# A change to a kernel

A Trainium2 kernel in raw Bass. Each change is traced through the code before it is run; then its result is given, and at the end why.

## The inputs

From the reference program:

~~~python
kernel_name = 'mk_prb_d1_jaxref_r4_92c536'
~~~

The reference program's inputs, by name, type and shape:

~~~text
L0_attn_x: float32 [4, 1024, 256]
L0_attn_W_qkv: float32 [256, 768]
L0_attn_b_qkv: float32 [768]
L0_attn_W_out: float32 [256, 256]
L0_attn_b_out: float32 [256]
L0_ffn_w_gate: float32 [16, 256]
L0_ffn_w1_e: float32 [16, 128, 256]
L0_ffn_w3_e: float32 [16, 128, 256]
L0_ffn_w2_e: float32 [16, 256, 128]
L0_ffn_w1_s: float32 [256, 256]
L0_ffn_w3_s: float32 [256, 256]
L0_ffn_w2_s: float32 [256, 256]
~~~

## The kernel

This version passes the check below. Parts that the changes do not touch are left out, as marked.

~~~python
from contextlib import ExitStack
import numpy as np
import concourse.bass as bass
from concourse import mybir
F32 = mybir.dt.float32
BF16 = mybir.dt.bfloat16
I32, U32 = mybir.dt.int32, mybir.dt.uint32
ALU = mybir.AluOpType
ACT = mybir.ActivationFunctionType
AX = mybir.AxisListType
P = 128
B, T, C = 4, 1024, 256
N = B * T
H, D = 16, 16
NT = N // P
TPB = T // P
CC = C // P
E, F = 16, 128
# ... lines 19 to 24 stand in the diff
NG = B * H // HG
GR = HG * D
QH = T // 2
# ... lines 28 to 34 left out
def need(eng, sem, n):
    if isinstance(n, int) and n <= 0:
        return
    eng.wait_ge(sem, n)
def wait_alone(eng, sem, n, passed):
    eng.wait_ge(sem, n)
    eng.sem_inc(passed, 1)
class Chain:
    def __init__(self, eng, sem, passed=None):
        self.eng, self.sem, self.passed, self.base, self.n = eng, sem, passed, 0, 0
    def link(self, ins):
        self.n += 1
        ins.then_inc(self.sem, 1)
        self.follow(self.passed)
# ... lines 49 to 52 left out
    def follow(self, passed):
        if passed is None:
            self.eng.wait_ge(self.sem, self.base + self.n)
        else:
            wait_alone(self.eng, self.sem, self.base + self.n, passed)
# ... lines 58 to 61 left out
def steps(eng, n, per, total, work):
    deepest = max(lag for lag, _ in work)
    def round_(j, count=per):
        for s in range(count):
            for lag, part in work:
                k = j * per + s - lag
                if isinstance(k, int) and not 0 <= k < total:
                    continue
                part(k, (s - lag) % per, j + (s - lag) // per)
    round_(0)
    with eng.Fori(1, n) as j:
        round_(j)
    round_(n, deepest)
def stage_a(nc, x, w_qkvg, b_qkv, rope, s_q, s_k, s_v, s_xn, keep, first):
    W = 3 * C + E
    with ExitStack() as ctx:
        sb = lambda n, s, d=F32: ctx.enter_context(nc.sbuf_tensor(n, s, d))
        ps = lambda n, s: ctx.enter_context(nc.psum_tensor(n, s, F32))
        sem = lambda n: ctx.enter_context(nc.semaphore(n))
        xs = sb("xs", [P, NT, C])
# ... lines 82 to 88 left out
        ident = keep["ident"]
# ... lines 90 to 95 left out
        xn = sb("xn_a", [P, 4, C])
        xt = sb("xt_a", [P, 2, CC, P])
        qks = sb("qks", [P, 2, 2 * C])
        rc = sb("rc", [P, 2, 2 * C])
        rs = sb("rs", [P, 2, 2 * C])
        qr = sb("qr", [P, 2, 2 * C])
        r1 = sb("r1", [P, 2, 4, P])
        stg = sb("stg", [P, 2, 3, 4, 4 * P], BF16)
        vst = sb("vst", [P, 2, H, VW])
        lg = sb("lg", [P, NT, E])
        gb = {n: sb("g_" + n, sh) for n, sh in dict(
            ex=[P, TPB, E], sc=[P, TPB, E], hi=[P, TPB * G, 2], lo=[P, TPB * G, 2], m1=[P, TPB * G],
            m2=[P, TPB * G], gs=[P, TPB, G], gt=[P, TPB, G, G], ge=[P, TPB, G, G], lt4=[P, G, G],
            rank=[P, TPB, G], ok=[P, TPB, G], ms=[P, TPB, E], top=[P, TPB, 8], a=[P, TPB, PAD + E], bq=[P, TPB, PAD + E],
            c=[P, TPB, PAD + E], ex2=[P, TPB, PAD + E], cnt=[P, TPB], ws=[P, TPB],
            kth=[P, TOPK], mw=[P, TPB, TOPK, E]).items()}
        pT = [ps(f"pT{i}", [P, 512]) for i in range(2)]
# ... lines 113 to 121 left out
        xn_ok, xT_ok, xt_ok = sem("xn_ok"), sem("xT_ok"), sem("xt_ok")
# ... lines 123 to 125 left out
        st_out = [sem(f"st_out{i}") for i in range(2)]
        v_out = [sem(f"v_out{i}") for i in range(2)]
        xn_out = [sem(f"xn_out{i}") for i in range(4)]
        lg_ok, ex_ok, ex_used = sem("lg_ok"), sem("ex_ok"), sem("ex_used")
        sel_ok, mats_ok = sem("sel_ok"), sem("mats_ok")
        passed, passed_dve = sem("passed_a"), sem("passed_dve_a")
        block = ctx.enter_context(nc.Block())
        x_tiles = x.rearrange("b (n p) c -> b p n c", p=P)
        TURN, PROJ, ROT, BACK, SPLIT = 2, 3, 4, 6, 7
        @block.sync
        def _(sp):
            sp.dma_start(brow[:, 0:3 * C], b_qkv.rearrange("(a c) -> a c", a=1)).then_inc(b_in, 16)
            sp.dma_start(xs[:, 0:TPB, :], x_tiles[0]).then_inc(x_in[0], 16)
            sp.dma_start(wsb[:], w_qkvg.rearrange("(c p) n -> p c n", p=P)).then_inc(w_in, 16)
            for b in range(1, B):
                sp.dma_start(xs[:, b * TPB:(b + 1) * TPB, :], x_tiles[b]).then_inc(x_in[b], 16)
            sp.dma_start(ropesb[:], rope.rearrange("(n p) a d -> p n a d", p=P)).then_inc(c_in, 16)
# ... lines 143 to 145 left out
            def store_xn(k, t, b):
                sp.wait_ge(xn_ok, k + 1)
                sp.dma_start(s_xn[bass.ds(k * P, P), :], xn[:, t % 4, :]).then_inc(xn_out[t % 4], 16)
            def store_v(k, t, b):
                sp.wait_ge(vs_ok, k + 1)
                sp.dma_start(s_v[bass.ds(k * P, P), :, :], vst[:, t % 2, :, :]).then_inc(v_out[t % 2], 16)
# ... lines 152 to 170 left out
            steps(sp, B, TPB, NT, [(0, store_xn), (PROJ, store_v), (SPLIT, store_parts)])
            for i in range(2):
                sp.wait_ge(v_out[i], 16 * NT // 2)
            load_values(sp, s_v, first["vt"], 0, 0, first["v_in"])
            for i in range(2):
                sp.wait_ge(st_out[i], 12 * 16 * B)
                sp.wait_ge(xn_out[2 * i], 16 * NT // 4)
                sp.wait_ge(xn_out[2 * i + 1], 16 * NT // 4)
        @block.gpsimd
        def _(pool):
            own = Chain(pool, pool_own)
            own.link(nc.gpsimd.memset(ident[:], 0.0))
            nc.gpsimd.affine_select(out=ident[:], in_=ident[:], compare_op=ALU.not_equal, fill=1.0, base=0,
                                    pattern=[[-1, P]], channel_multiplier=1).then_inc(id_ok, 1)
# ... lines 185 to 187 left out
            below = keep["below"]
            own.link(nc.gpsimd.memset(below[:], 1.0))
            nc.gpsimd.affine_select(out=below[:], in_=below[:], compare_op=ALU.is_gt, fill=0.0, base=0,
                                    pattern=[[1, P]], channel_multiplier=-1).then_inc(mats_ok, 1)
            pool.wait_ge(mats_ok, 2)
            nc.gpsimd.memset(first["kt"][KR:KR + MR, :, :], 1.0).then_inc(mats_ok, 1)
            pool.wait_ge(mats_ok, 3)
            pool.wait_ge(c_in, 16)
            def sines(k, t, b):
                sl = t % 2
                pool.wait_ge(qks_ok, k + 1)
                need(pool, qr_ok, k - 1)
                src = qks[:, sl, :].rearrange("p (h d) -> p h d", d=D)
                dst = rs[:, sl, :].rearrange("p (h d) -> p h d", d=D)
# ... lines 202 to 205 left out
                nc.gpsimd.tensor_tensor(dst[:, :, hd:D], src[:, :, 0:hd],
                                        sn[:, :, hd:D].to_broadcast([P, 2 * H, hd]), ALU.mult).then_inc(rs_ok, 1)
                nc.gpsimd.tensor_tensor(rc[:, sl, :].rearrange("p (h d) -> p h d", d=D), src,
                                        ropesb[:, t, 0:1, :].to_broadcast([P, 2 * H, D]), ALU.mult).then_inc(rc_ok, 1)
            def part3(k, t, b):
                sl, hh, c0 = t % 2, t // 4, (t % 4) * P
# ... lines 212 to 216 left out
        def _(dve):
            own = Chain(dve, dve_own)
            v = nc.vector
            v.memset(brow[:, 3 * C:W], 0.0).then_inc(b0_ok, 1)
# ... lines 221 to 227 left out
            def spread(t0, t1):
                for t in range(t0, t1):
                    last = v.bn_aggr(mv[:, t, :], bnst[:, t, :])
# ... lines 231 to 241 left out
            for t in range(TPB):
                last = v.bn_stats(bnst[:, t, :], xs[:, t, :])
# ... lines 244 to 255 left out
            def other_stats(k, t, b):
                if not isinstance(k, int):
                    return
                if t < 6:
                    for n in range(TPB + 4 * t, TPB + 4 * t + 4):
                        dve.wait_ge(x_in[n // TPB], 16)
                        last = v.bn_stats(bnst[:, n, :], xs[:, n, :])
                    if t == 5:
                        last.then_inc(stats_ok, 1)
                if t == 6:
                    dve.wait_ge(stats_ok, 1)
                    for n in range(TPB, NT):
                        last = v.bn_aggr(mv[:, n, :], bnst[:, n, :])
                    last.then_inc(stats_ok, 1)
# ... lines 270 to 305 left out
        def _(act):
# ... lines 307 to 314 left out
            def root(k, t, b):
                if isinstance(k, int) and t == 6:
                    act.wait_ge(var_ok, 2)
                    nc.scalar.activation(std[:, TPB:NT], var[:, TPB:NT], ACT.Sqrt).then_inc(std_ok, 1)
            def turn(k, t, b):
                act.wait_ge(xT_ok, k + 1)
                need(act, vg_ok, k - 1)
                nc.scalar.activation(xt[:, t % 2, :, :], pT[t % 2][:, 0:C].rearrange("p (c n) -> p c n", c=CC),
                                     ACT.Copy).then_inc(xt_ok, 1)
# ... lines 324 to 353 left out
        def _(pe):
            pe.wait_ge(id_ok, 1)
            pe.wait_ge(ones_ok, 1)
            pe.wait_ge(w_in, 16)
            pe.wait_ge(b3_in, 48)
            def turn(k, t, b):
                pe.wait_ge(xn_ok, k + 1)
                need(pe, xt_ok, k - 1)
                for c in range(CC):
                    mm = pe.transpose(pT[t % 2][:, c * P:(c + 1) * P], xn[:, t % 4, c * P:(c + 1) * P], ident[:])
                mm.then_inc(xT_ok, 1)
            def project(k, t, b):
                pe.wait_ge(xt_ok, k + 1)
                need(pe, qks_ok, k - 1)
                pe.matmul(pQ[t % 2][:, :], ones3[:], bias3[:, 0:2 * C], start=True, stop=False)
                for c in range(CC):
                    mm = pe.matmul(pQ[t % 2][:, :], xt[:, t % 2, c, :], wsb[:, c, 0:2 * C],
                                   start=False, stop=(c == CC - 1))
                mm.then_inc(qk_ok, 1)
                need(pe, lg_ok, k - 1)
                pe.matmul(pV[t % 2][:, 0:C + E], ones3[:], bias3[:, 2 * C:W], start=True, stop=False)
                for c in range(CC):
                    mm = pe.matmul(pV[t % 2][:, 0:C + E], xt[:, t % 2, c, :], wsb[:, c, 2 * C:W],
                                   start=False, stop=(c == CC - 1))
                mm.then_inc(vg_ok, 1)
            def back(k, t, b):
                pe.wait_ge(qr_ok, k + 1)
                need(pe, r1_ok, k - 1)
                for blk in range(4):
                    mm = pe.transpose(pR[t % 2][:, blk * P:(blk + 1) * P], qr[:, t % 2, blk * P:(blk + 1) * P],
                                      ident[:])
                mm.then_inc(qrT_ok, 1)
            steps(pe, B, TPB, NT, [(BACK, back), (TURN, turn), (PROJ, project)])
ROOT_LINKS, ROUTE_LINKS = 5, 42
PAD = 8
def route(nc, dve, own, gb, keep, b, piece, ex_ok, ex_used, sel_ok, passed):
# ... lines 390 to 393 left out
    rows = bass.ds(b * TPB, TPB)
# ... lines 395 to 417 left out
    if piece == 3:
# ... lines 419 to 423 left out
        for t in range(TPB):
            last = v.max(gb["top"][:, t, :], gb["ms"][:, t, :])
# ... lines 426 to 432 left out
    if piece == 5:
# ... lines 434 to 437 left out
        v.tensor_copy(keep["sel"][:, rows, :], gb["a"][:, :, PAD:]).then_inc(sel_ok, 1)
# ... lines 439 to 457 left out
QUADS = 16
# ... lines 459 to 463 left out
def halve(nc, own, a, width):
# ... lines 465 to 476 stand in the diff
    g.tensor_copy(plan["filled"][:], plan["ifull"][:]).then_inc(counters_ok, 1)
def plan_counts(nc, own, plan, keep, counters_ok, nt_ok):
    full = [P, E, NT]
    own.eng.wait_ge(counters_ok, 1)
    own.link(nc.vector.tensor_tensor(plan["full"][:], keep["tot"][:].unsqueeze(2).to_broadcast(full),
                                     plan["filled"][:].unsqueeze(1).to_broadcast(full), ALU.is_gt))
    nc.vector.tensor_reduce(plan["nt"][:], plan["full"][:], AX.X, ALU.add).then_inc(nt_ok, 1)
def plan_offsets(nc, own, plan, nt_ok, sums_ok):
    g = nc.gpsimd
    wait_alone(own.eng, nt_ok, 1, own.passed)
# ... lines 487 to 500 left out
    own.link(g.tensor_copy(keep["where"][:].rearrange("p (n k) -> p n k", k=TOPK), plan["prod"][:, :, :, 0]))
def plan_tiles(nc, own, plan, sums_ok, eid_ok):
# ... lines 503 to 507 left out
    nc.vector.tensor_scalar(plan["eidc"][:], plan["eidf"][:], float(E - 1), None, ALU.min).then_inc(eid_ok, 1)
Q_RUNS = [(0, 1, 3), (1, 1, 2), (2, 1, 1)]
K_RUNS = [(0, 3, 1), (0, 2, 1), (0, 1, 1)]
def load_operands(eng, s_q, s_k, qt, kt, gi, done):
    for src, dst, runs in ((s_q[0], qt[:, 0, :, :], Q_RUNS), (s_q[1], qt[:, 1, :, :], Q_RUNS), (s_k, kt, K_RUNS)):
        row = 0
        for part, count, rep in runs:
            heads = bass.ds(gi % 4 * HG, HG)
            parts = src[bass.ds(gi // 4, 1), part:part + count, :, heads, :].rearrange("b a d h t -> (b a) d (h t)")
            if rep > 1:
                parts = parts.to_broadcast([rep, D, parts.shape[2]])
            end = row + count * rep * D
            eng.dma_start(dst[row:end], parts).then_inc(done, 16)
            row = end
# ... lines 522 to 528 stand in the diff
        qt = [first["qt"], sb("qt1", [P, 2, HG, QH], BF16)]
        kt = [first["kt"], sb("kt1", [P, HG, T], BF16)]
        vt = [first["vt"], sb("vt1", [P, KC, HG * VW])]
# ... lines 532 to 540 left out
        ident = keep["ident"]
# ... lines 542 to 545 left out
        qk_in = [first["qk_in"], sem("qk_in1")]
        v_in = [first["v_in"], sem("v_in1")]
# ... lines 548 to 551 left out
        mrow_in = [sem(f"mrow_in{i}") for i in range(2)]
        osb_ok, rec_ok = sem("osb_ok"), sem("rec_ok")
# ... lines 554 to 569 stand in the diff
            more = {2: ["out"], 10: ["out"], ROWS1: ["rows"], ROWS0: ["rows"]}.get(k, [])
            return tasks + more
        FIRST = AHEAD + 1
        FIRST_ROWS = 18
        before = [sum(len(uses(i)) for i in range(k)) for k in range(QUADS + 1)]
        PER = before[QUADS]
        def place(g, k, i):
            return FIRST + g * PER + before[k] + i
        @block.sync
        def _(sp):
            def load(buf, gi):
                load_operands(sp, s_q, s_k, qt[buf], kt[buf], gi, qk_in[buf])
            def load_v(buf, j, gg):
                load_values(sp, s_v, vt[buf], j, gg, v_in[buf])
            def rows(use, half, buf):
                sp.wait_ge(mx_free, use + 1)
                sp.dma_start(qt[buf][KR:KR + MR, half, :, :], mrow[:, half, :]).then_inc(mrow_in[half], 16)
            def store(use, half, j, gg):
                sp.wait_ge(mx_free, use + 1)
                dst = s_o[bass.ds((j // 2) * T + half * QH, QH), bass.ds((j % 2) * 2 * GR + gg * GR, GR)]
                sp.dma_start(dst.rearrange("(n p) c -> p n c", p=P),
                             on[:, half, :, :, :].rearrange("p n h d -> p n (h d)")).then_inc(o_out[half], 16)
# ... lines 592 to 611 left out
            def weights(g):
                w_in = keep["w_in"]
                if g == 0:
# ... lines 615 to 618 left out
                    sp.dma_start(keep["w13"][:], w13.rearrange("(c p) e n -> p c e n", p=P)).then_inc(w_in, 16)
                    return
                sp.dma_start(keep["w2"][:], w2).then_inc(w_in, 16)
                sp.dma_start(keep["w_out"][:], w_out.rearrange("(c p) n -> p c n", p=P)).then_inc(w_in, 16)
                sp.dma_start(keep["b_out"][:], b_out.rearrange("(a c) -> a c", a=1).to_broadcast([P, C]))\
                    .then_inc(w_in, 16)
# ... lines 625 to 631 stand in the diff
            sp.wait_ge(mrow_in[0], 16 * (NG + 1))
            sp.wait_ge(eid_in, 32)
        @block.gpsimd
        def _(pool):
            own = Chain(pool, pool_own, passed)
            own.link(nc.gpsimd.memset(identb[:], 0.0))
            nc.gpsimd.affine_select(out=identb[:], in_=identb[:], compare_op=ALU.not_equal, fill=1.0, base=0,
                                    pattern=[[-1, P]], channel_multiplier=1).then_inc(id_ok, 1)
            wait_alone(pool, id_ok, 1, passed)
            nc.gpsimd.memset(kt[1][KR:KR + MR, :, :], 1.0).then_inc(row1_ok, 1)
# ... lines 642 to 648 stand in the diff
                own.link(nc.gpsimd.tensor_scalar(mp[:, half, 0, :], mx[:, half, :], -1.0, 0.0, ALU.mult, ALU.add))
                own.link(nc.gpsimd.tensor_tensor(mrest[:], mx[:, half, :], mp[:, half, 0, :], ALU.add))
# ... lines 651 to 653 left out
            def send(n, sl, uses):
                if not (isinstance(uses, int) and uses == 0):
# ... lines 656 to 667 stand in the diff
                for gg in range(2):
                    g = j * 2 + gg
                    for half in (1, 0):
                        i = gg * 2 + 1 - half
                        split(2 * g + 2 - half, half, place(g, SWITCH - 1 if half else SWITCH + 7, 1))
                        if not isinstance(j, int):
                            send(4 * j + i, i % 2, 2 * j + i // 2)
                        elif i == 0:
# ... lines 676 to 682 stand in the diff
            rounds(pool, NG // 2, body)
            for i in range(2):
                wait_alone(pool, plan_out[i], 64 * NT // 2, passed)
        @block.scalar
        def _(act):
            def body(j):
                for gg in range(2):
                    g = j * 2 + gg
                    for k in range(QUADS):
                        q = g * QUADS + k
                        need(act, pv_ok, q - 1)
                        for i in range(4):
                            act.wait_ge(st_ok, q * 4 + i + 1)
                            nc.scalar.activation(pr[:, (k % 2) * 4 + i, :], pst[i % 2][:, :], ACT.Exp, scale=SCALE)\
                                .then_inc(exp_ok, 1)
                            if k % 8 == 1 and i == 1:
                                u = 2 * g + k // 8 - 1
                                if not (isinstance(u, int) and u < 0):
                                    take_o(u, (k // 8 + 1) % 2)
            def take_o(u, half):
                act.wait_ge(pv_ok, 8 * (u + 1))
                nc.scalar.activation(osb[:, :], po[half][:, :], ACT.Copy).then_inc(osb_ok, 1)
            act.wait_ge(pre_ok, 1)
            nc.scalar.activation(keep["tot"][:], pst[1][:, 0:E], ACT.Copy).then_inc(keep_ok, 1)
            act.wait_ge(pre_ok, 2)
            nc.scalar.activation(keep["pre"][:].rearrange("p n e -> p (n e)"), po[1][:, :], ACT.Copy)\
                .then_inc(keep_ok, 1)
            act.wait_ge(po_ok, 1)
            rounds(act, NG // 2, body)
            take_o(2 * NG - 1, 1)
        @block.vector
        def _(dve):
# ... lines 715 to 719 left out
            def maxrows(use, slot, half, sent):
                dve.wait_ge(mx_full, use + 1)
                need(dve, mrow_in[half], 16 * sent)
                nc.vector.tensor_copy(mrow[:, half, :], pm[slot][0:48, 0, 0:P]).then_inc(mx_free, 1)
            def normalise(use, slot, half, u, outs):
                dve.wait_ge(mx_full, use + 1)
                o = pm[slot][:, 0, :].rearrange("p (m w) -> p m w", w=32)
                nc.vector.reciprocal(rec[:].unsqueeze(2), o[:, :, D:VW]).then_inc(rec_ok, 1)
                dve.wait_ge(rec_ok, u + 1)
                need(dve, o_out[half], outs * 16)
                nc.vector.tensor_tensor(on[:, half, :, :, :].rearrange("p n h d -> p (n h) d"), o[:, :, 0:D],
                                        rec[:].unsqueeze(2).to_broadcast([P, 16, D]), ALU.mult).then_inc(mx_free, 1)
            planned = Chain(dve, plan_dve)
# ... lines 733 to 741 left out
            def body(j):
                for gg in range(2):
                    g = j * 2 + gg
                    for k in range(QUADS):
# ... lines 746 to 749 left out
                        for i, what in enumerate(uses(k)):
                            use = place(g, k, i)
                            slot = (FIRST + before[k] + i) % 2
# ... lines 753 to 768 left out
        def _(pe):
# ... lines 770 to 827 left out
            def body(j):
                for gg in range(2):
                    g = j * 2 + gg
                    for k in range(QUADS):
# ... lines 832 to 844 left out
                        slots = [(FIRST + before[k] + i) % 2 for i in range(len(us))]
# ... lines 846 to 870 left out
            end = FIRST + NG * PER
            turn_out(end % 2, end, 2 * NG - 1)
BUF_D, EARLY = 8, 4
def load_token_tile(eng, x, s_xn, s_o, keep, k, buf):
    rows = bass.ds(k * P, P)
    done = keep["in_ok"][buf]
# ... lines 877 to 892 stand in the diff
        ht = sb("ht_c", [P, 2, P])
        ys = sb("ys_c", [P, 4, C])
# ... lines 895 to 901 stand in the diff
            sem("c_" + n) for n in ("xT_ok", "xt_ok", "gu_ok", "sg_ok", "hb_ok", "hT_ok", "ht_ok", "yy_ok", "ys_ok"))
        passed = sem("passed_c")
        block = ctx.enter_context(nc.Block())
        UP, HT, DOWN = 1, 3, 4
        @block.sync
# ... lines 907 to 936 stand in the diff
                act.wait_ge(xT_ok, k + 1)
                need(act, gu_ok, k - 1)
                nc.scalar.activation(xt[:, t % 2, :, :], pT[t % 2][:, 0:C].rearrange("p (c n) -> p c n", c=CC),
                                     ACT.Copy).then_inc(xt_ok, 1)
            def silu(k, t, j):
                act.wait_ge(gu_ok, k + 1)
                need(act, hb_ok, k - 1)
                nc.scalar.activation(sg[:, t % 2, :], pG[t % 2][:, 0:F], ACT.Silu).then_inc(sg_ok, 1)
# ... lines 945 to 954 stand in the diff
                nc.vector.tensor_copy(ys[:, t % 4, :], pY[t % 2][:, 0:C]).then_inc(ys_ok, 1)
            def turned(k, t, j):
                dve.wait_ge(hT_ok, k + 1)
                need(dve, yy_ok, k - 1)
                nc.vector.tensor_copy(ht[:, t % 2, :], pH[t % 2][:, 0:P]).then_inc(ht_ok, 1)
            def gated(k, t, j):
                dve.wait_ge(sg_ok, k + 1)
                need(dve, hT_ok, k - 1)
                nc.vector.tensor_tensor(hb[:, t % 2, :], pG[t % 2][:, F:2 * F], sg[:, t % 2, :], ALU.mult)\
                    .then_inc(hb_ok, 1)
            steps(dve, NX // PER, PER, NX, [(DOWN, output), (HT, turned), (UP, gated)])
# ... lines 966 to 975 stand in the diff
                if t % LOOK == 0:
                    pe.load(expert[t:t + LOOK], eid[0:1, bass.ds(k, LOOK)])
            def chosen(t):
                return bass.ds(pe.snap(expert[t], min_val=0, max_val=E - 1), 1)
            def turn(k, t, j):
                pe.wait_ge(g_in[t], 16 * (j + 1))
                need(pe, xt_ok, k - 1)
                for c in range(CC):
                    mm = pe.transpose(pT[t % 2][:, c * P:(c + 1) * P], xg[:, t, c * P:(c + 1) * P], ident[:])
                mm.then_inc(xT_ok, 1)
            def up(k, t, j):
                pe.wait_ge(xt_ok, k + 1)
# ... lines 988 to 992 left out
                mm.then_inc(gu_ok, 1)
            def turn_h(k, t, j):
                pe.wait_ge(hb_ok, k + 1)
                need(pe, ht_ok, k - 1)
                pe.transpose(pH[t % 2][:, 0:P], hb[:, t % 2, :], ident[:]).then_inc(hT_ok, 1)
            def down(k, t, j):
                pe.wait_ge(ht_ok, k + 1)
# ... lines 1000 to 1003 left out
            steps(pe, NX // PER, PER, NX, [(0, look_up), (0, turn), (DOWN, down), (HT, turn_h), (UP, up)])
def stage_d(nc, x, s_xn, s_o, s_y, out, keep):
    PER, HALF, BUF = 8, 4, BUF_D
    used = lambda t, j, n: j * PER // n + t // n
    with ExitStack() as ctx:
        sb = lambda n, s, d=F32: ctx.enter_context(nc.sbuf_tensor(n, s, d))
        sem = lambda n: ctx.enter_context(nc.semaphore(n))
# ... lines 1011 to 1017 stand in the diff
        hb = sb("hb_d", [P, 2, NS, F])
        ht = sb("ht_d", [P, 2, NS, P])
        ys = sb("ys_d", [P, 2, C])
        ident = keep["ident"]
        pT, pG, pH, pA = ([ctx.enter_context(nc.psum_tensor(f"d_{n}{i}", [P, 512], F32)) for i in range(2)]
# ... lines 1023 to 1030 stand in the diff
        od = out.rearrange("b t c -> (b t) c")
        UP, HT, SUM, DOWN = 1, 3, 3, 4
        @block.sync
        def _(sp):
            def load(k, t, j):
                if isinstance(k, int) and k < EARLY:
                    return
# ... lines 1038 to 1066 stand in the diff
                act.wait_ge(xT_ok, k + 1)
                need(act, pa_ok, k - BUF + 1)
                nc.scalar.activation(xot[:, t % BUF, :, :], pT[t % 2][:, :].rearrange("p (k n) -> p k n", k=4), ACT.Copy)\
                    .then_inc(xt_ok, 1)
            def silu(k, t, j):
                act.wait_ge(gu_ok, k + 1)
                need(act, hb_ok, k - 1)
                nc.scalar.activation(sg[:, t % 2, :, :],
                                     pG[t % 2][:, :].rearrange("p (s g f) -> p s g f", s=NS, g=2)[:, :, 0, :], ACT.Silu)\
                    .then_inc(sg_ok, 1)
            steps(act, NT // PER, PER, NT, [(0, turned), (UP, silu)])
        @block.vector
        def _(dve):
            own = Chain(dve, dve_own)
            v = nc.vector
            def output(k, t, j):
                dve.wait_ge(pa_ok, k + 1)
                dve.wait_ge(acc_ok, k + 1)
                need(dve, y_out[t % 2], used(t, j, 2) * 16)
                v.tensor_tensor(ys[:, t % 2, :], pA[t % 2][:, 0:C], acc[:, t % 2, :], ALU.add).then_inc(ys_ok, 1)
            def turned(k, t, j):
                dve.wait_ge(hT_ok, k + 1)
                need(dve, pa_ok, k - 1)
                v.tensor_copy(ht[:, t % 2, :, :], pH[t % 2][:, 0:NS * P].rearrange("p (s n) -> p s n", s=NS))\
                    .then_inc(ht_ok, 1)
            def gated(k, t, j):
                dve.wait_ge(sg_ok, k + 1)
                need(dve, hT_ok, k - 1)
                v.tensor_tensor(hb[:, t % 2, :, :],
                                pG[t % 2][:, :].rearrange("p (s g f) -> p s g f", s=NS, g=2)[:, :, 1, :],
                                sg[:, t % 2, :, :], ALU.mult).then_inc(hb_ok, 1)
            def combine(k, t, j):
                own.base, own.n = k * TOPK, 0
# ... lines 1100 to 1106 stand in the diff
                                                 in1=acc[:, t % 2, :], op0=ALU.mult, op1=ALU.add)
                    if n < TOPK - 1:
                        own.link(ins)
                ins.then_inc(acc_ok, 1)
            steps(dve, NT // PER, PER, NT, [(DOWN, output), (HT, turned), (UP, gated), (SUM, combine)])
        @block.tensor
        def _(pe):
            def turn(k, t, j):
                pe.wait_ge(in_ok[t % BUF], 48 * (used(t, j, BUF) + 1))
                need(pe, xt_ok, k - 1)
                for n in range(4):
                    mm = pe.transpose(pT[t % 2][:, n * P:(n + 1) * P],
                                      xo[:, t % BUF, n // 2, (n % 2) * P:(n % 2 + 1) * P], ident[:])
                mm.then_inc(xT_ok, 1)
            def up(k, t, j):
                pe.wait_ge(xt_ok, k + 1)
                need(pe, hb_ok, k - 1)
                for c in range(CC):
                    mm = pe.matmul(pG[t % 2][:, :], xot[:, t % BUF, c, :],
                                   w13[:, c, E:E + NS, :].rearrange("p s n -> p (s n)"),
                                   start=(c == 0), stop=(c == CC - 1))
                mm.then_inc(gu_ok, 1)
            def turn_h(k, t, j):
                pe.wait_ge(hb_ok, k + 1)
                need(pe, ht_ok, k - 1)
                for n in range(NS):
                    mm = pe.transpose(pH[t % 2][:, n * P:(n + 1) * P], hb[:, t % 2, n, :], ident[:])
                mm.then_inc(hT_ok, 1)
            def down(k, t, j):
                pe.wait_ge(ht_ok, k + 1)
                need(pe, ys_ok, k - 1)
                for c in range(CC):
                    pe.matmul(pA[t % 2][:, 0:C], xot[:, t % BUF, 2 + c, :], wo[:, c, :], start=(c == 0), stop=False)
                for n in range(NS):
                    mm = pe.matmul(pA[t % 2][:, 0:C], ht[:, t % 2, n, :], w2[:, E + n, :], start=False,
                                   stop=(n == NS - 1))
                mm.then_inc(pa_ok, 1)
            steps(pe, NT // PER, PER, NT, [(0, turn), (DOWN, down), (HT, turn_h), (UP, up)])
def program(nc, x, w_qkvg, b_qkv, rope, w13, w2, w_out, b_out, out):
    s_q = nc.dram_tensor("s_q", [2, B, 3, D, H, QH], BF16).ap()
    s_k = nc.dram_tensor("s_k", [B, 3, D, H, T], BF16).ap()
# ... lines 1148 to 1155 stand in the diff
            sel=sb("sel", [P, NT, E], BF16),
            mk=sb("mk", [P, NT, TOPK, E]),
            wk=sb("wk", [P, NT, TOPK]),
            pre=sb("pre", [P, NT, E]),
            tot=sb("tot", [P, E]),
            cntf=sb("cntf", [P, E]), cnt=sb("cnt", [P, E], BF16),
            ones=sb("ones", [P, P], BF16), below=sb("below", [P, P], BF16),
# ... lines 1163 to 1169 stand in the diff
            w_in=ctx.enter_context(nc.semaphore("w_in_c")))
        first = dict(
# ... lines 1172 to 1180 stand in the diff
    angle = (np.arange(T, dtype=np.float32)[:, None] * inv[None, :]).astype(np.float64)
# ... lines 1182 to 1206 left out
~~~

## The check

Each version is built for the chip and then run in the instruction-level simulator with its race detector on. The run must end, and the outputs must be finite and agree with the reference within bounds. A version can fail by a data race, a semaphore race, a deadlock, NaN or inf, wrong values, a read of memory that it has not written, or a refusal by the build. The simulator fills memory that was never written with NaN and refuses most reads of bytes that still belong to an earlier tile. The race detector takes semaphore waits and drains, with what follows from them, as order. Queue order serves between TensorE's matmuls and transposes, except in the row-tile case below; on another engine it does not order a compute instruction's write after an earlier compute instruction's read, whatever the distance. It also counts as data races, when nothing orders them, two engines on one PSUM bank and 32-partition quadrant, reads included; two matmuls from different row tiles of one tiling mode into one bank and quadrant; and two Pool instructions in which different Q7 cores both read or both write the same 16 partitions, the cores being counted from each operand's start partition. A wait on an engine's compute instruction covers its earlier compute instructions. Most reads of SBUF or PSUM bytes last written under another tensor's name are refused, padding included.

## Change 1, to the kernel above

~~~diff
--- before.py
+++ after.py
@@ -19,6 +19,7 @@
 NS = 2
 G, TOPG, TOPK = 4, 2, 4
 NX = N * TOPK // P + E
+RW = C + 1
 EPS = 1e-5
 ROPE_BASE = 10000.0
 HG = 4
@@ -465,12 +466,17 @@
     while width > 1:
         width //= 2
         own.link(nc.gpsimd.tensor_tensor(a[..., 0:width], a[..., 0:width], a[..., width:2 * width], ALU.add))
-def plan_counters(nc, own, plan, s_idx, zero_out, counters_ok):
+def plan_counters(nc, own, plan, s_xg, spare_out, counters_ok):
     g = nc.gpsimd
-    own.link(g.memset(plan["zero"][:], 0.0))
-    g.dma_start(s_idx.rearrange("(p n) a -> p (n a)", p=P), plan["zero"][:]).then_inc(zero_out, 16)
-    own.link(g.iota(plan["itok"][:], [[P, NT]], base=0, channel_multiplier=1))
-    own.link(g.tensor_copy(plan["tok"][:], plan["itok"][:]))
+    own.link(g.iota(plan["ispare"][:], [[P, NX]], base=N * TOPK, channel_multiplier=1))
+    own.link(g.tensor_copy(plan["spare"][:], plan["ispare"][:]))
+    for i in range(4):
+        tiles = slice(i * NX // 4, (i + 1) * NX // 4)
+        column = s_xg.rearrange("(n p) w -> p n w", p=P)[:, tiles, C:RW]
+        g.dma_start(column, plan["spare"][:, tiles].unsqueeze(2),
+                    allow_slow_non_contiguous=True).then_inc(spare_out, 16)
+    own.link(g.iota(plan["itok"][:], [[P * TOPK, NT], [1, TOPK]], base=0, channel_multiplier=TOPK))
+    own.link(g.tensor_copy(plan["tok"][:], plan["itok"][:].rearrange("p (n k) -> p n k", k=TOPK)))
     own.link(g.iota(plan["itile"][:], [[P, 2]], base=0, channel_multiplier=1))
     own.link(g.tensor_copy(plan["tile"][:], plan["itile"][:]))
     own.link(g.iota(plan["ifull"][:], [[P, NT]], base=0, channel_multiplier=0))
@@ -522,7 +528,7 @@
 def load_values(eng, s_v, vt, j, gg, done):
     eng.dma_start(vt[:, :, :], s_v[bass.ds((j // 2) * T, T), bass.ds((j % 2) * 2 * HG + gg * HG, HG), :]
                   .rearrange("(n p) h w -> p n (h w)", p=P)).then_inc(done, 16)
-def stage_b(nc, s_q, s_k, s_v, s_o, s_idx, w13, w2, w_out, b_out, keep, first):
+def stage_b(nc, s_q, s_k, s_v, s_o, s_xn, s_xg, w13, w2, w_out, b_out, keep, first):
     with ExitStack() as ctx:
         sb = lambda n, s, d=F32: ctx.enter_context(nc.sbuf_tensor(n, s, d))
         sem = lambda n: ctx.enter_context(nc.semaphore(n))
@@ -554,16 +560,18 @@
         o_out = [sem(f"o_out{i}") for i in range(2)]
         pool_own, passed = sem("pool_own_b"), sem("passed_b")
         plan = {n: sb("p_" + n, sh, d) for n, sh, d in (
-            ("zero", [P, NX], F32), ("itok", [P, NT], I32), ("tok", [P, NT], F32), ("itile", [P, 2], I32),
+            ("spare", [P, NX], F32), ("ispare", [P, NX], I32), ("itok", [P, NT * TOPK], I32), ("tok", [P, NT, TOPK], F32),
+            ("itile", [P, 2], I32),
             ("tile", [P, 2], F32), ("ifull", [P, NT], I32), ("full", [P, E, NT], F32), ("c0", [P, E], F32),
             ("c1", [P, E], F32), ("nt", [P, E], F32), ("off", [P, E], F32), ("pos", [P, NT, E], F32),
             ("prod", [P, NT, TOPK, E], F32),
             ("le", [P, 2, E], F32), ("eidf", [P, 2], F32), ("eidc", [P, 2], I32), ("filled", [P, NT], F32),
-            ("slot", [P, 2, TOPK], U32), ("data", [P, 2], F32))}
-        plan_own, zero_out, slot_ok = sem("plan_own"), sem("zero_out"), sem("slot_ok")
+            ("slot", [P, 2, TOPK], U32), ("rows", [P, 2, TOPK, RW], F32))}
+        plan_own, spare_out, slot_ok = sem("plan_own"), sem("spare_out"), sem("slot_ok")
         eid_ok, eid_in = sem("eid_ok"), sem("eid_in")
         counters_ok, nt_ok, sums_ok, plan_dve = sem("counters_ok"), sem("nt_ok"), sem("sums_ok"), sem("plan_dve")
         plan_out = [sem(f"plan_out{i}") for i in range(2)]
+        row_in = [sem(f"row_in{i}") for i in range(2)]
         block = ctx.enter_context(nc.Block())
         def uses(k):
             tasks = [(AHEAD + 2 * k + i) % 32 for i in range(2)]
@@ -625,7 +633,6 @@
             rounds(sp, NG // 2, body)
             for i in range(2):
                 sp.wait_ge(plan_out[i], 64 * NT // 2)
-            sp.dma_start(keep["idf"][:], s_idx.rearrange("(q a p) o -> a q (p o)", q=2, p=P)).then_inc(keep["idf_in"], 16)
             store(FIRST + NG * PER, 1, NG // 2 - 1, 1)
             for i in range(2):
                 sp.wait_ge(o_out[i], 16 * NG)
@@ -642,7 +649,7 @@
             wait_alone(pool, row1_ok, 1, passed)
             start = own.n
             planned = Chain(pool, plan_own, passed)
-            plan_counters(nc, planned, plan, s_idx, zero_out, counters_ok)
+            plan_counters(nc, planned, plan, s_xg, spare_out, counters_ok)
             def split(n, half, last_use):
                 own.base, own.n = start + n * 4, 0
                 wait_alone(pool, mx_free, last_use + 1, passed)
@@ -656,12 +663,16 @@
                     wait_alone(pool, plan_out[sl], 64 * uses, passed)
                 nc.gpsimd.tensor_copy(plan["slot"][:, sl, :], keep["where"][:, bass.ds(n * TOPK, TOPK)])\
                     .then_inc(slot_ok, 1)
-                nc.gpsimd.tensor_copy(plan["data"][:, sl:sl + 1], plan["tok"][:, bass.ds(n, 1)]).then_inc(slot_ok, 1)
+                nc.gpsimd.tensor_copy(plan["rows"][:, sl, :, C:RW], plan["tok"][:, bass.ds(n, 1), :].rearrange("p a k -> p k a"))\
+                    .then_inc(slot_ok, 1)
+                pool.dma_start(plan["rows"][:, sl, :, 0:C],
+                               s_xn[bass.ds(n * P, P), :].unsqueeze(1).to_broadcast([P, TOPK, C])).then_inc(row_in[sl], 16)
                 wait_alone(pool, slot_ok, 2 * (n + 1), passed)
+                wait_alone(pool, row_in[sl], 16 * (uses + 1), passed)
                 for k in range(TOPK):
                     pool.indirect_dma_start(
-                        out=s_idx, out_offset=bass.IndirectOffsetOnAxis(ap=plan["slot"][:, sl, k:k + 1], axis=0),
-                        in_=plan["data"][:, sl:sl + 1], in_offset=None).then_inc(plan_out[sl], 16)
+                        out=s_xg, out_offset=bass.IndirectOffsetOnAxis(ap=plan["slot"][:, sl, k:k + 1], axis=0),
+                        in_=plan["rows"][:, sl, k, :], in_offset=None).then_inc(plan_out[sl], 16)
             split(0, 0, 15)
             plan_offsets(nc, planned, plan, nt_ok, sums_ok)
             def body(j):
@@ -676,7 +687,7 @@
                             wait_alone(pool, keep_ok, 2, passed)
                             plan_places(nc, planned, plan, keep)
                         elif i == 1:
-                            wait_alone(pool, zero_out, 16, passed)
+                            wait_alone(pool, spare_out, 64, passed)
                         else:
                             for n in (2 * i - 4, 2 * i - 3):
                                 send(n, n % 2, n // 2)
@@ -877,16 +888,14 @@
     eng.dma_start(keep["xr"][:, buf, :], x.rearrange("b t c -> (b t) c")[rows, :]).then_inc(done, 16)
     eng.dma_start(keep["xo"][:, buf, 0, :], s_xn[rows, :]).then_inc(done, 16)
     eng.dma_start(keep["xo"][:, buf, 1, :], s_o[rows, :]).then_inc(done, 16)
-def stage_c(nc, x, s_xn, s_o, s_idx, s_y, keep):
+def stage_c(nc, x, s_xn, s_o, s_xg, s_y, keep):
     PER, HALF = 8, 4
     with ExitStack() as ctx:
         sb = lambda n, s, d=F32: ctx.enter_context(nc.sbuf_tensor(n, s, d))
         sem = lambda n: ctx.enter_context(nc.semaphore(n))
         w13, w2, eid = keep["w13"], keep["w2"], keep["eid"]
-        idf, idf_in = keep["idf"], keep["idf_in"]
-        idx = sb("idx", [P, NX], U32)
-        slot = sb("slot_c", [P, 2, HALF], U32)
-        xg = sb("xg", [P, PER, C])
+        slot = sb("slot_c", [P, PER], U32)
+        xg = sb("xg", [P, PER, RW])
         xt = sb("xt_c", [P, 2, CC, P])
         sg = sb("sg_c", [P, 2, F])
         hb = sb("hb_c", [P, 2, F])
@@ -895,7 +904,7 @@
         ident = keep["ident"]
         pT, pG, pH, pY = ([ctx.enter_context(nc.psum_tensor(f"c_{n}{i}", [P, 512], F32)) for i in range(2)]
                           for n in ("pT", "pG", "pH", "pY"))
-        idT_ok, idx_ok, slot_ok = (sem("c_" + n) for n in ("idT_ok", "idx_ok", "slot_ok"))
+        slot_ok = sem("c_slot_ok")
         g_in = [sem(f"g_in{i}") for i in range(PER)]
         y_out = [sem(f"yc_out{i}") for i in range(4)]
         xT_ok, xt_ok, gu_ok, sg_ok, hb_ok, hT_ok, ht_ok, yy_ok, ys_ok = (
@@ -907,30 +916,27 @@
         def _(sp):
             for k in range(EARLY):
                 load_token_tile(sp, x, s_xn, s_o, keep, k, k)
-            def store(k, t, j):
-                sp.wait_ge(ys_ok, k + 1)
-                sp.dma_start(s_y[bass.ds(k * P, P), :], ys[:, t % 4, :]).then_inc(y_out[t % 4], 16)
-            steps(sp, NX // PER, PER, NX, [(DOWN, store)])
-            for i in range(4):
-                sp.wait_ge(y_out[i], 16 * NX // 4)
+            def load(k, t, j):
+                need(sp, xT_ok, k - PER + 1)
+                need(sp, slot_ok, k - PER + 1)
+                sp.dma_start(xg[:, t, :], s_xg[bass.ds(k * P, P), :]).then_inc(g_in[t], 16)
+            steps(sp, NX // PER, PER, NX, [(0, load)])
         @block.gpsimd
         def _(pool):
-            pool.wait_ge(idx_ok, 1)
-            def gather(k, t, j):
-                half = t // HALF
-                if t % HALF == 0:
-                    if not isinstance(j, int):
-                        for i in range(HALF):
-                            wait_alone(pool, g_in[t + i], 16 * j, passed)
-                    nc.gpsimd.tensor_copy(slot[:, half, :], idx[:, bass.ds(k, HALF)]).then_inc(slot_ok, 1)
-                    wait_alone(pool, slot_ok, 2 * j + half + 1, passed)
+            def place(k, t, j):
+                wait_alone(pool, g_in[t], 16 * (j + 1), passed)
                 if not isinstance(j, int):
-                    wait_alone(pool, xT_ok, k - PER + 1, passed)
+                    wait_alone(pool, y_out[t % 4], 16 * (2 * j + t // 4 - 1), passed)
+                nc.gpsimd.tensor_copy(slot[:, t:t + 1], xg[:, t, C:RW]).then_inc(slot_ok, 1)
+            def store(k, t, j):
+                wait_alone(pool, slot_ok, k + 1, passed)
+                wait_alone(pool, ys_ok, k + 1, passed)
                 pool.indirect_dma_start(
-                    out=xg[:, t, :], out_offset=None, in_=s_xn,
-                    in_offset=bass.IndirectOffsetOnAxis(ap=slot[:, half, t % HALF:t % HALF + 1], axis=0))\
-                    .then_inc(g_in[t], 16)
-            steps(pool, NX // PER, PER, NX, [(0, gather)])
+                    out=s_y, out_offset=bass.IndirectOffsetOnAxis(ap=slot[:, t:t + 1], axis=0),
+                    in_=ys[:, t % 4, :], in_offset=None).then_inc(y_out[t % 4], 16)
+            steps(pool, NX // PER, PER, NX, [(DOWN, store), (0, place)])
+            for i in range(4):
+                wait_alone(pool, y_out[i], 16 * NX // 4, passed)
         @block.scalar
         def _(act):
             def turned(k, t, j):
@@ -945,10 +951,6 @@
             steps(act, NX // PER, PER, NX, [(0, turned), (UP, silu)])
         @block.vector
         def _(dve):
-            dve.wait_ge(idT_ok, 2)
-            for q in range(2):
-                last = nc.vector.tensor_copy(idx[:, q * NX // 2:(q + 1) * NX // 2], pT[q][:, 0:NX // 2])
-            last.then_inc(idx_ok, 1)
             def output(k, t, j):
                 dve.wait_ge(yy_ok, k + 1)
                 need(dve, y_out[t % 4], (2 * j + t // 4) * 16)
@@ -966,10 +968,6 @@
         @block.tensor
         def _(pe):
             pe.wait_ge(keep["w_in"], 64)
-            pe.wait_ge(idf_in, 16)
-            for q in range(2):
-                pe.transpose(pT[q][:, 0:NX // 2], idf[:, q, :], ident[0:NX // 2, 0:NX // 2]).then_inc(idT_ok, 1)
-            pe.wait_ge(idx_ok, 1)
             LOOK = 4
             expert = [pe.alloc_register(f"expert{t}") for t in range(PER)]
             def look_up(k, t, j):
@@ -1011,7 +1009,6 @@
         w13, w2, wo, bo = keep["w13"], keep["w2"], keep["w_out"], keep["b_out"]
         xr, xo, in_ok = keep["xr"], keep["xo"], keep["in_ok"]
         xot = sb("xot", [P, BUF, 4, P])
-        slot = sb("slot_d", [P, 2, HALF * TOPK], U32)
         yg = sb("yg", [P, BUF, TOPK, C])
         acc = sb("acc", [P, 2, C])
         sg = sb("sg_d", [P, 2, NS, F])
@@ -1023,8 +1020,8 @@
                           for n in ("pT", "pG", "pH", "pA"))
         yg_in = [sem(f"yg_in{i}") for i in range(BUF)]
         y_out = [sem(f"yd_out{i}") for i in range(2)]
-        slot_ok, xT_ok, xt_ok, gu_ok, sg_ok, hb_ok, hT_ok, ht_ok, pa_ok, acc_ok, ys_ok = (
-            sem("d_" + n) for n in ("slot_ok", "xT_ok", "xt_ok", "gu_ok", "sg_ok", "hb_ok", "hT_ok", "ht_ok",
+        xT_ok, xt_ok, gu_ok, sg_ok, hb_ok, hT_ok, ht_ok, pa_ok, acc_ok, ys_ok = (
+            sem("d_" + n) for n in ("xT_ok", "xt_ok", "gu_ok", "sg_ok", "hb_ok", "hT_ok", "ht_ok",
                                     "pa_ok", "acc_ok", "ys_ok"))
         dve_own, passed = sem("dve_own_d"), sem("passed_d")
         block = ctx.enter_context(nc.Block())
@@ -1038,29 +1035,16 @@
                 need(sp, xT_ok, k - BUF + 1)
                 need(sp, acc_ok, k - BUF + 1)
                 load_token_tile(sp, x, s_xn, s_o, keep, k, t % BUF)
+            def load_y(k, t, j):
+                need(sp, acc_ok, k - BUF + 1)
+                rows = s_y[bass.ds(k * P * TOPK, P * TOPK), :].rearrange("(p r) c -> p r c", r=TOPK)
+                sp.dma_start(yg[:, t % BUF, :, :], rows).then_inc(yg_in[t % BUF], 16)
             def store(k, t, j):
                 sp.wait_ge(ys_ok, k + 1)
                 sp.dma_start(od[bass.ds(k * P, P), :], ys[:, t % 2, :]).then_inc(y_out[t % 2], 16)
-            steps(sp, NT // PER, PER, NT, [(0, load), (DOWN + 1, store)])
+            steps(sp, NT // PER, PER, NT, [(0, load), (0, load_y), (DOWN + 1, store)])
             for i in range(2):
                 sp.wait_ge(y_out[i], 16 * NT // 2)
-        @block.gpsimd
-        def _(pool):
-            def gather(k, t, j):
-                half = t // HALF
-                if t % HALF == 0:
-                    if not isinstance(j, int):
-                        wait_alone(pool, acc_ok, k - HALF, passed)
-                    nc.gpsimd.tensor_copy(slot[:, half, :], keep["where"][:, bass.ds(k * TOPK, HALF * TOPK)])\
-                        .then_inc(slot_ok, 1)
-                    wait_alone(pool, slot_ok, 2 * j + half + 1, passed)
-                for n in range(TOPK):
-                    place = (t % HALF) * TOPK + n
-                    pool.indirect_dma_start(
-                        out=yg[:, t % BUF, n, :], out_offset=None, in_=s_y,
-                        in_offset=bass.IndirectOffsetOnAxis(ap=slot[:, half, place:place + 1], axis=0))\
-                        .then_inc(yg_in[t % BUF], 16)
-            steps(pool, NT // PER, PER, NT, [(0, gather)])
         @block.scalar
         def _(act):
             def turned(k, t, j):
@@ -1100,7 +1084,7 @@
                 dve.wait_ge(in_ok[t % BUF], 48 * (used(t, j, BUF) + 1))
                 need(dve, ys_ok, k - 1)
                 own.link(v.tensor_tensor(acc[:, t % 2, :], xr[:, t % BUF, :], bo[:], ALU.add))
-                dve.wait_ge(yg_in[t % BUF], 64 * (used(t, j, BUF) + 1))
+                dve.wait_ge(yg_in[t % BUF], 16 * (used(t, j, BUF) + 1))
                 for n in range(TOPK):
                     w = keep["wk"][:, bass.ds(k, 1), n:n + 1].rearrange("p a b -> p (a b)")
                     ins = v.scalar_tensor_tensor(out=acc[:, t % 2, :], in0=yg[:, t % BUF, n, :], scalar=w,
@@ -1148,8 +1132,8 @@
     s_v = nc.dram_tensor("s_v", [N, H, VW], F32).ap()
     s_xn = nc.dram_tensor("s_xn", [N, C], F32).ap()
     s_o = nc.dram_tensor("s_o", [N, C], F32).ap()
-    s_idx = nc.dram_tensor("s_idx", [NX * P, 1], F32).ap()
-    s_y = nc.dram_tensor("s_y", [NX * P, C], F32).ap()
+    s_xg = nc.dram_tensor("s_xg", [NX * P, RW], F32).ap()
+    s_y = nc.dram_tensor("s_y", [N * TOPK + NX * P, C], F32).ap()
     with ExitStack() as ctx:
         sb = lambda n, shape, d=F32: ctx.enter_context(nc.sbuf_tensor(n, shape, d))
         keep = dict(
@@ -1163,7 +1147,6 @@
             where=sb("where", [P, NT * TOPK], U32),
             eid=sb("eid", [1, 2 * P], I32),
             ident=sb("ident", [P, P]),
-            idf=sb("idf", [NX // 2, 2, P]), idf_in=ctx.enter_context(nc.semaphore("idf_in")),
             w13=sb("w13s", [P, CC, E + NS, 2 * F]), w2=sb("w2s", [P, E + NS, C]),
             w_out=sb("wos", [P, CC, C]), b_out=sb("bos", [P, C]),
             in_ok=[ctx.enter_context(nc.semaphore(f"in_ok{i}")) for i in range(BUF_D)],
@@ -1172,9 +1155,9 @@
             qt=sb("qt0", [P, 2, HG, QH], BF16), kt=sb("kt0", [P, HG, T], BF16), vt=sb("vt0", [P, KC, HG * VW]),
             qk_in=ctx.enter_context(nc.semaphore("qk_in0")), v_in=ctx.enter_context(nc.semaphore("v_in0")))
         stage_a(nc, x, w_qkvg, b_qkv, rope, s_q, s_k, s_v, s_xn, keep, first)
-        stage_b(nc, s_q, s_k, s_v, s_o, s_idx, w13, w2, w_out, b_out, keep, first)
+        stage_b(nc, s_q, s_k, s_v, s_o, s_xn, s_xg, w13, w2, w_out, b_out, keep, first)
         keep.update(xr=sb("xr", [P, BUF_D, C]), xo=sb("xo", [P, BUF_D, 2, C]))
-        stage_c(nc, x, s_xn, s_o, s_idx, s_y, keep)
+        stage_c(nc, x, s_xn, s_o, s_xg, s_y, keep)
         stage_d(nc, x, s_xn, s_o, s_y, out, keep)
 def rope_table():
     inv = (1.0 / ROPE_BASE ** (np.arange(0, D, 2, dtype=np.float32) / np.float32(D))).astype(np.float32)
~~~

### Trace

1. Hunks in order.
 - `RW = C + 1` = 257.
 - `plan_counters`: the zeroing of `s_idx` goes. Four DMAs write column 256 of `s_xg` from `spare`, raising `spare_out`; `tok` becomes [P, 32, 4].
 - `stage_b`: new buffers `spare`, `ispare`, `rows`; new semaphores `row_in`. The `idf` load goes.
 - `send`: loads `s_xn` rows into `rows` and scatters them to `s_xg`.
 - The wait on `zero_out` for 16 becomes `spare_out` for 64.
 - `stage_c`: SP loads `xg` densely. Pool copies the destination column to `slot` and scatters `ys` to `s_y`. The index transposes go.
 - `stage_d`: the Pool gather is replaced by `load_y`, and the `yg_in` count goes from 64 to 16 per use.
 - `program`: `s_xg` is [18432, 257], `s_y` is [34816, 256], and `idf` is gone.

2. Numbers: N = 4096, NX = 4096*4/128 + 16 = 144, so 18432 slots. Spare value = 16384 + 128n + p, from 16384 to 34815. `s_y` has 34816 rows, so the last index is in bounds and exact in fp32. The four slices hold 36 tiles each, 4608 one-element runs, and cover 0..143. `own.link` waits on the copy into `spare` before the DMAs read it.

3. Token codes: the iota gives 512n + k + 4p, which is 4*(128n + p) + k. `load_y` reads `s_y[ds(k*512, 512)]` as `(p r) c`, row 512k + 4p + r. The two maps agree. The `tok` slice [P,1,4] becomes [P,4,1], matching `rows[:, sl, :, C:RW]`.

4. Does `send` reuse `rows` too early? For n=0 and n=1, `uses` is 0 and both slots are fresh. For n=2, `plan_out[0]` must reach 64, which is all four scatters of n=0. At n=31 it must reach 64*15. The row DMA writes columns 0..255 and the copy writes column 256, so they are disjoint. The waits for 2*(n+1) on `slot_ok` and 16*(uses+1) on `row_in[sl]` precede the scatters. `row_in[sl]` has one DMA in flight at a time. `s_xn` was finished by the `xn_out` waits of stage A. Its repeated source is a broadcast, and the Trainium skill permits a repeated source on a DMA.

5. Can a spare value land over a token code? The first body waits for `spare_out` 64 at i == 1, before its sends at i = 2 and 3. All 4*16 increments are needed for 64, so the writes have landed. That closes the overlap on column 256. The tail wait on `plan_out` is 64*16 = 1024, the sum of 16 uses.

6. Space: `rows` takes 8224 bytes, `spare` and `ispare` 1152, and the token arrays grow by 768; `zero`, `data` and `idf` return 576 + 8 + 1024. Net growth is about 8.5 KB. The total cannot be formed from the printed allocations.

7. `stage_c` load: k=8 needs `xT_ok` 1 and `slot_ok` 1, so both readers of `xg[:, 0]` are done. At k=143 it needs 136 of each, which covers tile 135. PE waits for `g_in[t]` 16*(j+1), as does `place`.

8. `place` writes `slot[:, t]`. At k=8, t=0, j=1 it waits for `y_out[0]` 16*(2+0-1) = 16, the scatter of tile 0. At k=12, t=4 it waits for 32, tile 4. That protects the old index. `store` waits for `slot_ok` k+1, so the copy has completed, and for `ys_ok` k+1. DVE `output` for k=4 needs `y_out[0]` 16, the scatter of tile 0, so `ys` reuse is closed as well. Final counts are 16*36 = 576 for 36 stores each.

9. Cycle check: Pool runs store k-4 before place k. Store k-4 needs compute on tile k-4, whose `down` PE issues behind `turn` of tile k, so it needs load k, as place k does; load k needs only tile k-8. No cycle appears.

10. `stage_d`: `load_y` for k=8 needs `acc_ok` 1, after the last read of `yg[:, 0]`. One DMA gives 16 per use, matching 16*(used+1). SP store has lag 5 and the load waits concern tiles eight back, so progress continues. `s_y` rows 0..16383 are each scattered once in stage C, and its final `y_out` waits cover them.

11. Who writes columns 0..255 of every `s_xg` row before SP loads it? There are two writers of this new tensor. The spare DMAs write `C:RW` only. The scatters write 32*4*128 = 16384 full rows. The load `sp.dma_start(xg[:, t, :], s_xg[bass.ds(k * P, P), :])` reads all 18432. At least 2048 rows therefore have data columns that nothing wrote. The name is new in this diff, so no older unseen line can fill it. The earlier version zeroed its index table, so its padding gathered real row 0 of `s_xn`.

12. What follows from those rows? Unwritten memory is filled with NaN, so the load into `xg` reads NaN for the padding partitions. Does it stay harmless, since those rows go to spare rows of `s_y`? `turn` does `pe.transpose(..., xg[:, t, c * P:(c + 1) * P], ident[:])`. The Trainium skill gives a transpose as a matmul with identity, `out = in.T @ identity`. Under plain arithmetic, NaN times 0 spreads a padding row to all 128 tokens of a partly filled tile, and then to real rows of `s_y` and the output. If the mode passes data through instead, NaN that got into `xg` would still reach PSUM, `xt`, `pG`, the Silu result, `hb` and `ys` of those tokens. `up` and `down` keep tokens apart, so only that reading leaves the output finite.

13. Weighing: the ordering of the new Pool and SP traffic closes at the printed counts. The unfilled rows are certain for any routing, because 16384 writes cannot fill 18432 slots. The read is of a tensor's own unwritten DRAM, filled with NaN rather than belonging to another tensor, so NaN on the way is likelier than a refused read. The remaining route to a pass is a pass-through transpose with only final outputs tested. The forecast is that NaN turns up in stage C.

Verdict before the run: it produces NaN or inf (chance of passing: 22 in 100).

### Result

The version produced NaN or inf.

~~~text
NonfiniteError: s_xg has 17920 nan elements, 54.474708171206224%
~~~

## Trying a fix

Step 11 found it. The message's percentage makes one load 32896 elements, 128 rows of `RW` = 257; 17920 is 70 rows of 256 data columns. `s_xg` needs finite padding data before any scatter, best written beside the spare column, where the `spare_out` wait already orders the sends.

~~~diff
--- before.py
+++ after.py
@@ -471,6 +471,9 @@
     own.link(g.iota(plan["ispare"][:], [[P, NX]], base=N * TOPK, channel_multiplier=1))
     own.link(g.tensor_copy(plan["spare"][:], plan["ispare"][:]))
+    own.link(g.memset(plan["rows"][:, 0, 0, 0:C], 0.0))
     for i in range(4):
         tiles = slice(i * NX // 4, (i + 1) * NX // 4)
+        data = s_xg.rearrange("(n p) w -> p n w", p=P)[:, tiles, 0:C]
+        g.dma_start(data, plan["rows"][:, 0, 0:1, 0:C].to_broadcast([P, NX // 4, C])).then_inc(spare_out, 16)
         column = s_xg.rearrange("(n p) w -> p n w", p=P)[:, tiles, C:RW]
         g.dma_start(column, plan["spare"][:, tiles].unsqueeze(2),
@@ -688,5 +691,5 @@
                             plan_places(nc, planned, plan, keep)
                         elif i == 1:
-                            wait_alone(pool, spare_out, 64, passed)
+                            wait_alone(pool, spare_out, 128, passed)
                         else:
                             for n in (2 * i - 4, 2 * i - 3):
~~~

Four zero DMAs fill columns 0..255 of all 18432 rows, beside the four spare-column DMAs. Eight DMAs give 128 on `spare_out`, awaited before the first send overwrites either `s_xg` or the zero source in `rows`. No buffer is added, and each new DMA has the 4608 runs of a column DMA. The remaining risks are the broadcast SBUF source and a fault later in stages C or D that the NaN hid; the counts there close as printed. Chance of passing: 85 in 100.

The patched version passed the check.

The run confirms that the fill ends the NaN and that `spare_out` at 128 meets the simulator's race check; the patched version was not run on a chip. It cures the fault: every `s_xg` row gets finite data before the sends overwrite the filled ones. It keeps the whole change. The only new wait is the one that `own.link` puts after the memset; the `spare_out` wait keeps its place with a larger count. The price is that memset and four more DMAs, which also fill the 16384 rows that `send` writes again.

## Why change 1 failed

The deciding rule comes from the check: memory never written holds NaN, and a version fails by NaN or inf. The message names `s_xg` itself, so loading such rows is enough to fail, whether or not their result is used. Before the change, the zeroed `s_idx` protected these lines: a padding slot named row 0 of `s_xn`, so each gather into `xg` brought real data.

On a chip the load itself does no damage, and padding results go to `s_y` rows from 16384, which stage D does not read. But `pe.transpose` mixes rows if it computes `in.T @ identity`, the form the Trainium skill gives. Leftover NaN or inf could then reach real tokens of a partly filled tile; finite leftovers would not.

The trace in hindsight. The forecast was right, and step 11 decided it by its count of written rows.

The first run settles the doubt in step 13 between a refused read and NaN: NaN was reported under the name of `s_xg`. It does not settle the transpose question of step 12, since the message names `s_xg`, not a later buffer. Step 6 left the space total open because allocations are not printed; the failing version reached the simulator, so it fitted, and the patched version adds no buffer. Its pass also bears out the counts that steps 7 to 10 traced in stages C and D, which the NaN could have hidden.

To carry over. When a dense load replaces a gather through an index table, count the rows and columns written against those the load reads. Padding rows need data in every column loaded, not only in the one that says where the result goes.
